# A change to a kernel

A Trainium2 kernel in Tile. Each change is traced through the code before it is run; then its result is given, and at the end why.

## The inputs

From the reference program:

~~~python
kernel_name = 'mk_decoder_preln_d1_seqx_r4_f31d9e'
~~~

The reference program's inputs, by name, type and shape:

~~~text
x: float32 [16, 128, 1024]
ctx_4096: float32 [16, 128, 1024]
L0_attn_Wqkv: float32 [1024, 768]
L0_attn_bqkv: float32 [768]
L0_attn_Wo: float32 [256, 1024]
L0_attn_bo: float32 [1024]
L0_xattn_Wq: float32 [512, 128]
L0_xattn_Wk: float32 [512, 128]
L0_xattn_Wv: float32 [512, 128]
L0_xattn_Wo: float32 [128, 512]
L0_xattn_bo: float32 [128]
L0_xattn_g: float32 [1, 128, 1]
L0_ffn_gate_Wq: int32 [2752, 512]
L0_ffn_up_Wq: int32 [2752, 512]
L0_ffn_down_Wq: int32 [1024, 1376]
L0_ffn_gate_scale: float32 [2752, 16]
L0_ffn_gate_zero: float32 [2752, 16]
L0_ffn_up_scale: float32 [2752, 16]
L0_ffn_up_zero: float32 [2752, 16]
L0_ffn_down_scale: float32 [1024, 43]
L0_ffn_down_zero: float32 [1024, 43]
~~~

## The kernel

This version passes the check below.

~~~python
import math
from collections import deque
from contextlib import ExitStack
import concourse.bass as bass
import concourse.tile as tile
from concourse import mybir
from concourse.bass import ds, ts
from concourse.masks import make_identity
from concourse._compat import with_exitstack
F32 = mybir.dt.float32
I32 = mybir.dt.int32
AF = mybir.ActivationFunctionType
ALU = mybir.AluOpType
AX = mybir.AxisListType
PSUM = bass.MemoryType.PSUM
P = 128
B, S, C = 16, 128, 1024
DH = C // 4
HEADS, DIM_HEAD = 8, 64
HIDDEN = HEADS * DIM_HEAD
INTER = 2752
GROUP = 64
EPS = 1e-5
CC = C // P
NB = C // P
TB = 512
BPT = TB // S
NT = B // BPT
JC = C // 2 // P
BLOCKS = [(b * 2 * P, min(P, (INTER - b * 2 * P) // 2)) for b in range(-(-INTER // (2 * P)))]
@with_exitstack
def decoder_layer(
    ctx: ExitStack,
    tc: tile.TileContext,
    x: bass.AP,
    cx: bass.AP,
    cxt: bass.AP,
    wqkv: bass.AP,
    bqk: bass.AP,
    bv: bass.AP,
    wo: bass.AP,
    bo: bass.AP,
    xwq: bass.AP,
    xwk: bass.AP,
    xwv: bass.AP,
    xwo: bass.AP,
    xbo: bass.AP,
    xg: bass.AP,
    gq: bass.AP,
    gsz: bass.AP,
    uq: bass.AP,
    usz: bass.AP,
    dq: bass.AP,
    dsz: bass.AP,
    out: bass.AP,
):
    nc = tc.nc
    const = ctx.enter_context(tc.tile_pool(name="const", bufs=1))
    xres = ctx.enter_context(tc.tile_pool(name="xres", bufs=1))
    stat = ctx.enter_context(tc.tile_pool(name="stat", bufs=1))
    small = ctx.enter_context(tc.tile_pool(name="small", bufs=4))
    ident = const.tile([P, P], F32, name="ident")
    make_identity(nc, ident)
    eps = const.tile([P, 1], F32, name="eps")
    nc.vector.memset(eps, EPS)
    X = [xres.tile([P, C], F32, name=f"X{b}", tag=f"X{b}") for b in range(B)]
    mv = stat.tile([P, B, 2], F32, name="mv")
    rstd = stat.tile([P, B], F32, name="rstd")
    def row_stats(b):
        st = small.tile([P, 2, 6], F32, name="bnst")
        for h in range(2):
            nc.vector.bn_stats(st[:, h, :], X[b][:, ts(h, 512)])
        nc.vector.bn_aggr(mv[:, b, :], st)
    def row_rstd(b0, n):
        r = rstd[:, ds(b0, n)]
        nc.scalar.activation(r, mv[:, ds(b0, n), 1], AF.Sqrt, bias=eps)
        nc.vector.reciprocal(r, r)
    def normalise(dst, src, b):
        nc.vector.tensor_scalar(
            dst, src, mv[:, b, 0:1], rstd[:, b : b + 1], ALU.subtract, ALU.mult
        )
    with (
        tc.tile_pool(name="a_w", bufs=1) as aw,
        tc.tile_pool(name="a_2", bufs=2) as a2,
        tc.tile_pool(name="a_ps", bufs=5, space=PSUM) as aps,
        tc.tile_pool(name="a_tr", bufs=3, space=PSUM) as atr,
    ):
        wqkv_sb = aw.tile([P, CC, 3 * DH], F32, name="wqkv_sb")
        wqkv_v = wqkv.rearrange("(cc p) f -> p cc f", p=P)
        wo_sb = aw.tile([P, DH // P, C], F32, name="wo_sb")
        bqk_sb = aw.tile([P, 4], F32, name="bqk_sb")
        bv_sb = aw.tile([P, DH], F32, name="bv_sb")
        bo_sb = aw.tile([P, C], F32, name="bo_sb")
        for b in range(BPT):
            nc.sync.dma_start(X[b], x[b])
        for c in range(0, CC, 2):
            nc.scalar.dma_start(wqkv_sb[:, c : c + 2, :], wqkv_v[:, c : c + 2, :])
        nc.scalar.dma_start(bqk_sb, bqk)
        nc.scalar.dma_start(bv_sb, bv.partition_broadcast(P).rearrange("p o f -> p (o f)"))
        nc.scalar.dma_start(bo_sb, bo.partition_broadcast(P).rearrange("p o f -> p (o f)"))
        nc.scalar.dma_start(wo_sb, wo.rearrange("(dc p) c -> p dc c", p=P))
        for b in range(BPT, B):
            nc.sync.dma_start(X[b], x[b])
        def project(t):
            bs = range(t * BPT, (t + 1) * BPT)
            for b in bs:
                row_stats(b)
            row_rstd(t * BPT, BPT)
            xnT = a2.tile([P, CC, TB], F32, name="xnT")
            for i, b in enumerate(bs):
                xn = a2.tile([P, C], F32, name="xn")
                normalise(xn, X[b], b)
                nc.gpsimd.tensor_tensor(X[b], X[b], bo_sb, ALU.add)
                for h in range(2):
                    tr = atr.tile([P, 4, P], F32, name="tr")
                    for j in range(4):
                        nc.tensor.transpose(tr[:, j, :], xn[:, ts(4 * h + j, P)], ident)
                    dst = xnT[:, ts(h, 4), ts(i, S)]
                    if h == 0:
                        nc.vector.tensor_copy(dst, tr)
                    else:
                        nc.scalar.copy(dst, tr)
            qkT = a2.tile([P, 4, TB], F32, name="qkT")
            for f in range(4):
                ps = aps.tile([P, TB], F32, name="mm")
                for c in range(CC):
                    nc.tensor.matmul(
                        ps,
                        wqkv_sb[:, c, ts(f, P)],
                        xnT[:, c, :],
                        start=(c == 0),
                        stop=(c == CC - 1),
                    )
                nc.scalar.activation(
                    qkT[:, f, :], ps, AF.Identity, bias=bqk_sb[:, f : f + 1]
                )
            v = a2.tile([P, BPT, DH], F32, name="v")
            for i in range(BPT):
                ps = aps.tile([P, DH], F32, name="mm")
                for c in range(CC):
                    nc.tensor.matmul(
                        ps,
                        xnT[:, c, ts(i, S)],
                        wqkv_sb[:, c, 2 * DH : 3 * DH],
                        start=(c == 0),
                        stop=(c == CC - 1),
                    )
                nc.vector.tensor_tensor(v[:, i, :], ps, bv_sb, ALU.add)
            return qkT, v
        def weigh(qkT):
            scale = 1.0 / math.sqrt(DH)
            ps = aps.tile([P, BPT, S], F32, name="mm")
            for i in range(BPT):
                for d in range(2):
                    nc.tensor.matmul(
                        ps[:, i, :],
                        qkT[:, d, ts(i, S)],
                        qkT[:, 2 + d, ts(i, S)],
                        start=(d == 0),
                        stop=(d == 1),
                    )
            nmax = small.tile([P, BPT], F32, name="nmax")
            nc.vector.tensor_reduce(nmax, ps, AX.X, ALU.max, negate=True)
            nc.vector.tensor_scalar(nmax, nmax, scale, None, ALU.mult)
            at = a2.tile([P, BPT, S], F32, name="at")
            den = small.tile([P, BPT], F32, name="den")
            for i in range(BPT):
                nc.scalar.activation(
                    at[:, i, :],
                    ps[:, i, :],
                    AF.Exp,
                    bias=nmax[:, i : i + 1],
                    scale=scale,
                    accum_out=den[:, i : i + 1],
                )
            nc.vector.reciprocal(den, den)
            nc.vector.tensor_tensor(
                at, at, den.unsqueeze(2).to_broadcast([P, BPT, S]), ALU.mult
            )
            return at
        def attend(t, at, v):
            tr = atr.tile([P, BPT, S], F32, name="tr")
            for i in range(BPT):
                nc.tensor.transpose(tr[:, i, :], at[:, i, :], ident)
            atT = a2.tile([P, BPT, S], F32, name="atT")
            nc.vector.tensor_copy(atT, tr)
            oT = a2.tile([P, 2, TB], F32, name="oT")
            for d in range(2):
                ps = aps.tile([P, BPT, S], F32, name="mm")
                for i in range(BPT):
                    nc.tensor.matmul(
                        ps[:, i, :], v[:, i, ts(d, P)], atT[:, i, :], start=True, stop=True
                    )
                nc.scalar.copy(oT[:, d, :], ps.rearrange("p i s -> p (i s)"))
            for i in range(BPT):
                b = t * BPT + i
                for h in range(2):
                    ps = aps.tile([P, 512], F32, name="mm")
                    for d in range(2):
                        nc.tensor.matmul(
                            ps,
                            oT[:, d, ts(i, S)],
                            wo_sb[:, d, ts(h, 512)],
                            start=(d == 0),
                            stop=(d == 1),
                        )
                    nc.vector.tensor_tensor(X[b][:, ts(h, 512)], ps, X[b][:, ts(h, 512)], ALU.add)
        qkv = project(0)
        for t in range(NT):
            qkT, v = qkv
            at = weigh(qkT)
            if t + 1 < NT:
                qkv = project(t + 1)
            attend(t, at, v)
            for b in range(t * BPT, (t + 1) * BPT):
                row_stats(b)
    row_rstd(0, B)
    with (
        tc.tile_pool(name="b_w", bufs=1) as bw,
        tc.tile_pool(name="b_1", bufs=1) as b1,
        tc.tile_pool(name="b_2", bufs=2) as b2,
        tc.tile_pool(name="b_3", bufs=3) as b3,
        tc.tile_pool(name="b_ps", bufs=4, space=PSUM) as bps,
        tc.tile_pool(name="b_k", bufs=1, space=PSUM) as bpk,
        tc.tile_pool(name="b_tr", bufs=2, space=PSUM) as btr,
    ):
        wq_sb = bw.tile([P, HIDDEN], F32, name="wq_sb")
        wk_sb = bw.tile([P, HIDDEN], F32, name="wk_sb")
        wv_sb = bw.tile([P, 4, S], F32, name="wv_sb")
        xwo_sb = bw.tile([P, 4, S], F32, name="xwo_sb")
        g_sb = bw.tile([P, HEADS, S], F32, name="g_sb")
        xbo_sb = bw.tile([P, 1], F32, name="xbo_sb")
        gs_sb = bw.tile([P, 1], F32, name="gs_sb")
        ones = bw.tile([P, P], F32, name="ones")
        nc.sync.dma_start(wk_sb, xwk)
        nc.sync.dma_start(wq_sb, xwq)
        nc.sync.dma_start(wv_sb, xwv.rearrange("(r p) s -> p r s", p=P))
        nc.sync.dma_start(xwo_sb, xwo.rearrange("(r p) o -> p r o", p=P))
        nc.sync.dma_start(xbo_sb, xbo)
        nc.sync.dma_start(gs_sb, xg)
        nc.vector.tensor_scalar(gs_sb, gs_sb, math.sqrt(S), None, ALU.mult)
        nc.vector.memset(ones, 1.0)
        tc.keep_in_program_order(nc.scalar.preload_act_table_set("natural_log_exp_and_others"))
        def mix_weights():
            D = DIM_HEAD
            for e in range(2):
                ps = bps.tile([P, 4, S], F32, name="mm")
                for r in range(4):
                    nc.tensor.matmul(
                        ps[:, r, :],
                        wv_sb[ts(e, D), r, :],
                        xwo_sb[ts(e, D), r, :],
                        start=True,
                        stop=True,
                    )
                dst = g_sb.rearrange("p (r e) o -> p e r o", e=2)[:, e]
                nc.scalar.mul(dst, ps, D**-0.5)
        pend = deque()
        def later(units, fn):
            pend.append([units, fn])
        def tick():
            for p in pend:
                p[0] -= 1
            due = [p for p in pend if p[0] <= 0]
            for p in due:
                pend.remove(p)
            for p in due:
                p[1]()
        def load_ctx(b):
            c = b3.tile([P, C], F32, name="cx")
            nc.sync.dma_start(c, cx[b])
            ct = b2.tile([P, NB, S], F32, name="cxt")
            nc.sync.dma_start(ct, cxt[b])
            return c, ct
        def key_unit(c_sb, oc, khT, ksum):
            ps = bpk.tile([P, 2, 512], F32, name="kps")
            for h in range(2):
                nc.tensor.matmul(
                    ps[:, h, :], wk_sb[:, ts(oc, P)], c_sb[:, ts(h, 512)], start=True, stop=True
                )
            nmax = small.tile([P, 1], F32, name="knmax")
            nc.vector.tensor_reduce(nmax, ps, AX.XY, ALU.max, negate=True)
            ke = b2.tile([P, 2, 512], F32, name="ke")
            nc.scalar.activation(ke, ps, AF.Exp, bias=nmax, accum_out=ksum[:, oc : oc + 1])
            def turn():
                kf = ke.rearrange("p h n -> p (h n)")
                for h in range(2):
                    tr = btr.tile([P, 4, P], F32, name="tr")
                    for j in range(4):
                        nc.tensor.transpose(tr[:, j, :], kf[:, ts(4 * h + j, P)], ident)
                    nc.scalar.copy(khT[:, ts(h, 4), ts(oc, P)], tr)
            later(2, turn)
        def query_unit(xn, nb, qs):
            ps = bps.tile([P, HEADS, DIM_HEAD], F32, name="mm")
            nc.tensor.matmul(
                ps.rearrange("p h d -> p (h d)"), xn[:, ts(nb, P)], wq_sb, start=True, stop=True
            )
            wide = [P, HEADS, DIM_HEAD]
            mx = small.tile([P, HEADS], F32, name="qmx")
            nc.vector.tensor_reduce(mx, ps, AX.X, ALU.max)
            qe = b3.tile(wide, F32, name="qe")
            nc.vector.tensor_tensor(qe, ps, mx.unsqueeze(2).to_broadcast(wide), ALU.subtract)
            nc.scalar.activation(qe, qe, AF.Exp)
            den = small.tile([P, HEADS], F32, name="qden")
            nc.vector.tensor_reduce(den, qe, AX.X, ALU.add)
            nc.vector.reciprocal(den, den)
            nc.gpsimd.tensor_tensor(qe, qe, den.unsqueeze(2).to_broadcast(wide), ALU.mult)
            def turn():
                qf = qe.rearrange("p h d -> p (h d)")
                tr = btr.tile([P, 4, P], F32, name="tr")
                for r in range(4):
                    nc.tensor.transpose(tr[:, r, :], qf[:, ts(r, P)], ident)
                nc.scalar.copy(qs[:, :, ts(nb, P)], tr)
            later(3, turn)
        def context(ct, khT, ksum, m_sb):
            ps = bps.tile([P, HIDDEN], F32, name="mm")
            for nb in range(NB):
                nc.tensor.matmul(
                    ps, ct[:, nb, :], khT[:, nb, :], start=(nb == 0), stop=(nb == NB - 1)
                )
            kc = b2.tile([P, HIDDEN], F32, name="kc")
            nc.scalar.copy(kc, ps)
            krec = small.tile([P, 4], F32, name="krec")
            nc.vector.reciprocal(krec, ksum)
            def mix():
                D = DIM_HEAD
                for q in range(2):
                    mp = bps.tile([P, 2, 2, S], F32, name="mm")
                    for i in range(2):
                        r = 2 * q + i
                        nc.tensor.matmul(
                            mp[:, i].rearrange("p e o -> p (e o)"),
                            kc[:, ts(r, P)],
                            g_sb[:, ts(r, 2), :].rearrange("p e o -> p (e o)"),
                            start=True,
                            stop=True,
                        )
                    for e in range(2):
                        half = ts(e, D)
                        nc.vector.tensor_tensor(
                            m_sb[half, ts(q, 2), :],
                            mp[half, :, e, :],
                            krec[half, ts(q, 2)].unsqueeze(2).to_broadcast([D, 2, S]),
                            ALU.mult,
                        )
            later(1, mix)
        def project_out(b, qs, m_sb):
            y = b2.tile([P, C], F32, name="y")
            sq = b2.tile([P, C], F32, name="sq")
            for h in range(2):
                ps = bps.tile([P, 512], F32, name="mm")
                for r in range(4):
                    nc.tensor.matmul(
                        ps, m_sb[:, r, :], qs[:, r, ts(h, 512)], start=(r == 0), stop=(r == 3)
                    )
                nc.scalar.activation(y[:, ts(h, 512)], ps, AF.Identity, bias=xbo_sb)
                nc.scalar.activation(sq[:, ts(h, 512)], ps, AF.Square, bias=xbo_sb)
            def norms():
                inv = b1.tile([P, C], F32, name="inv")
                for h in range(2):
                    ps = bps.tile([P, 512], F32, name="mm")
                    nc.tensor.matmul(ps, ones, sq[:, ts(h, 512)], start=True, stop=True)
                    nc.scalar.activation(inv[:, ts(h, 512)], ps, AF.Ln)
                nc.scalar.activation(inv, inv, AF.Exp, scale=-0.5)
                nc.vector.scalar_tensor_tensor(y, inv, 1e12, y, ALU.min, ALU.mult)
                nc.vector.scalar_tensor_tensor(X[b], y, gs_sb, X[b], ALU.mult, ALU.add)
                row_stats(b)
            later(2, norms)
        ctxs = [load_ctx(0), load_ctx(1)]
        mix_weights()
        for b in range(B):
            xn = b2.tile([P, C], F32, name="xn2")
            normalise(xn, X[b], b)
            khT = b1.tile([P, NB, HIDDEN], F32, name="khT")
            qs = b2.tile([P, 4, C], F32, name="qs")
            ksum = b2.tile([P, 4], F32, name="ksum")
            m_sb = b2.tile([P, 4, S], F32, name="m_sb")
            for oc in range(4):
                key_unit(ctxs[b][0], oc, khT, ksum)
                tick()
                query_unit(xn, 2 * oc, qs)
                tick()
                query_unit(xn, 2 * oc + 1, qs)
                tick()
            later(3, lambda a=(ctxs[b][1], khT, ksum, m_sb): context(*a))
            later(7, lambda a=(b, qs, m_sb): project_out(*a))
            if b + 2 < B:
                ctxs.append(load_ctx(b + 2))
        while pend:
            tick()
    row_rstd(0, B)
    with (
        tc.tile_pool(name="c_x", bufs=1) as cxp,
        tc.tile_pool(name="c_w", bufs=2) as cw,
        tc.tile_pool(name="c_st", bufs=2) as cst,
        tc.tile_pool(name="c_h", bufs=10) as ch,
        tc.tile_pool(name="c_sg", bufs=2) as csg,
        tc.tile_pool(name="c_gu", bufs=4, space=PSUM) as cgu,
        tc.tile_pool(name="c_o", bufs=4, space=PSUM) as cop,
    ):
        def unpack(raw, sz, dst_hi, dst_lo, w, shape):
            scale, zero = sz
            for dst, ops in (
                (dst_hi, (4, 15, ALU.logical_shift_right, ALU.bitwise_and)),
                (dst_lo, (15, None, ALU.bitwise_and)),
            ):
                nib = cst.tile([P, *shape], I32, name="nib", tag="nib")[:w]
                nc.vector.tensor_scalar(nib, raw, *ops)
                nc.vector.tensor_tensor(dst, nib, zero, ALU.subtract)
                nc.vector.tensor_tensor(dst, dst, scale, ALU.mult)
        def in_weights(q, szs, name, sub):
            blk, s = divmod(sub, 2)
            start, w = BLOCKS[blk]
            off = start + s * w
            raw = cst.tile([P, JC, P], I32, name="raw")[:, :, :w]
            nc.sync.dma_start(
                raw, q[:, ds(off, w)].rearrange("(jc p) f -> p jc f", p=P)
            )
            sz = cst.tile([P, JC, 2 * P], F32, name="sz")[:, :, : 2 * w]
            for g in range(4):
                rows = szs[:, ds(2 * off, 2 * w)].rearrange("(jc g) f -> g jc f", g=4)
                nc.sync.dma_start(
                    sz[ts(g, 32)], rows[g].partition_broadcast(32)
                )
            wt = cw.tile([P, 2, JC, P], F32, name=name)
            unpack(
                raw, (sz[:, :, :w], sz[:, :, w:]), wt[:, 0, :, :w], wt[:, 1, :, :w], P, [JC, w]
            )
            return wt
        def out_weights(blk, h, wt):
            start, w = BLOCKS[blk]
            raw = cst.tile([P, 512], I32, name="rawd", tag="raw")[:w]
            nc.sync.dma_start(raw, dq[ds(start // 2, w), ts(h, 512)])
            sz = cst.tile([P, 2, 512], F32, name="szd", tag="sz")[:w]
            for g in range(w // 32):
                row = dsz[start // GROUP + g, ts(h, 1024)].rearrange("(t f) -> t f", t=2)
                nc.sync.dma_start(sz[ts(g, 32)], row.partition_broadcast(32))
            unpack(
                raw, (sz[:, 0, :], sz[:, 1, :]), wt[:w, 0, ts(h, 512)], wt[:w, 1, ts(h, 512)],
                w, [512],
            )
        wg, wu, wd = {}, {}, {}
        def load_sub(sub):
            wg[sub] = in_weights(gq, gsz, "wg", sub)
            wu[sub] = in_weights(uq, usz, "wu", sub)
        def load_out(blk, h):
            if h == 0:
                wd[blk] = cw.tile([P, 2, C], F32, name="wd")
            out_weights(blk, h, wd[blk])
        xT = [cxp.tile([P, 2, JC, TB], F32, name=f"xT{t}", tag=f"xT{t}") for t in range(NT)]
        load_sub(0)
        for b in range(B):
            t, i = divmod(b, BPT)
            for n in range(2):
                xn = ch.tile([P, C // 2], F32, name="xn3", tag="h")
                normalise(xn, X[b].rearrange("p (j n) -> p n j", n=2)[:, n, :], b)
                tr = cop.tile([P, JC, P], F32, name="tr", tag="o")
                for j in range(JC):
                    nc.tensor.transpose(tr[:, j, :], xn[:, ts(j, P)], ident)
                dst = xT[t][:, n, :, ts(i, S)]
                if n == 0:
                    nc.vector.tensor_copy(dst, tr)
                else:
                    nc.scalar.copy(dst, tr)
        last = len(BLOCKS) - 1
        for blk, (start, w) in enumerate(BLOCKS):
            todo = {
                (0, 0): lambda: load_sub(2 * blk + 1),
                (0, 2): lambda: load_out(blk, 0) if blk == 0 else None,
                (0, 3): lambda: load_out(blk, 1) if blk == 0 else None,
                (1, 0): lambda: load_sub(2 * blk + 2) if blk < last else None,
                (2, 0): lambda: load_out(blk + 1, 0) if blk < last else None,
                (2, 1): lambda: load_out(blk + 1, 1) if blk < last else None,
            }
            hs = {}
            for s in range(2):
                for t in range(NT):
                    todo.get((s, t), lambda: None)()
                    sub = 2 * blk + s
                    pg = cgu.tile([P, TB], F32, name="pg", tag="gu")
                    pu = cgu.tile([P, TB], F32, name="pu", tag="gu")
                    for ps, wt in ((pg, wg[sub]), (pu, wu[sub])):
                        for k in range(2 * JC):
                            n, j = divmod(k, JC)
                            nc.tensor.matmul(
                                ps[:w],
                                wt[:, n, j, :w],
                                xT[t][:, n, j, :],
                                start=(k == 0),
                                stop=(k == 2 * JC - 1),
                            )
                    sg = csg.tile([P, TB], F32, name="sg")
                    nc.scalar.activation(sg[:w], pg[:w], AF.Silu)
                    h = ch.tile([P, TB], F32, name="h")
                    nc.vector.tensor_tensor(h[:w], sg[:w], pu[:w], ALU.mult)
                    hs[s, t] = h
            for t in range(NT):
                todo.get((2, t), lambda: None)()
                for i in range(BPT):
                    b = t * BPT + i
                    for c in range(2):
                        po = cop.tile([P, 512], F32, name="po", tag="o")
                        for s in range(2):
                            nc.tensor.matmul(
                                po,
                                hs[s, t][:w, ts(i, S)],
                                wd[blk][:w, s, ts(c, 512)],
                                start=(s == 0),
                                stop=(s == 1),
                            )
                        xb = X[b][:, ts(c, 512)]
                        nc.vector.tensor_tensor(xb, po, xb, ALU.add)
                    if blk == last:
                        nc.sync.dma_start(out[b], X[b])
def kernel(**inputs):
    import numpy as np
    import concourse.bacc as bacc
    from concourse.bass_utils import run_bass_kernel_spmd
    a = {k: np.asarray(v) for k, v in inputs.items()}
    order = np.concatenate(
        [start + s + 2 * np.arange(w) for start, w in BLOCKS for s in range(2)]
    )
    subs = [(start + s * w, w) for start, w in BLOCKS for s in range(2)]
    def scale_zero(scale, zero):
        sc, ze = scale[order].T, zero[order].T
        return np.concatenate([m[:, o : o + w] for o, w in subs for m in (sc, ze)], axis=1)
    n_down = INTER // GROUP
    down_sz = np.stack(
        [a["L0_ffn_down_scale"].T.reshape(n_down, 2, 512), a["L0_ffn_down_zero"].T.reshape(n_down, 2, 512)],
        axis=2,
    ).reshape(n_down, 2 * C)
    bqkv = a["L0_attn_bqkv"]
    data = {
        "x": a["x"],
        "cx": a["ctx_4096"],
        "cxt": a["ctx_4096"].transpose(0, 2, 1).reshape(B, NB, P, S).transpose(0, 2, 1, 3),
        "wqkv": a["L0_attn_Wqkv"],
        "bqk": bqkv[: 2 * DH].reshape(4, P).T,
        "bv": bqkv[2 * DH :].reshape(1, DH),
        "wo": a["L0_attn_Wo"],
        "bo": a["L0_attn_bo"].reshape(1, C),
        "xwq": a["L0_xattn_Wq"].T,
        "xwk": a["L0_xattn_Wk"].T,
        "xwv": a["L0_xattn_Wv"],
        "xwo": a["L0_xattn_Wo"].T,
        "xbo": a["L0_xattn_bo"].reshape(S, 1),
        "xg": a["L0_xattn_g"].reshape(S, 1),
        "gq": a["L0_ffn_gate_Wq"][order].T,
        "gsz": scale_zero(a["L0_ffn_gate_scale"], a["L0_ffn_gate_zero"]),
        "uq": a["L0_ffn_up_Wq"][order].T,
        "usz": scale_zero(a["L0_ffn_up_scale"], a["L0_ffn_up_zero"]),
        "dq": a["L0_ffn_down_Wq"].T,
        "dsz": down_sz,
    }
    nc = bacc.Bacc("TRN2", target_bir_lowering=False, num_devices=1)
    arrays, args = {}, []
    for name, v in data.items():
        v = np.ascontiguousarray(v)
        arrays[f"in_{name}"] = v
        args.append(
            nc.dram_tensor(f"in_{name}", v.shape, mybir.dt.from_np(v.dtype), kind="ExternalInput").ap()
        )
    res = nc.dram_tensor("out_0", (B, S, C), F32, kind="ExternalOutput").ap()
    with tile.TileContext(nc) as tc:
        decoder_layer(tc, *args, res)
    r = run_bass_kernel_spmd(nc, [arrays], core_ids=[0])
    return r.results[0]["out_0"]
~~~

## The check

Each version is built for the chip and then run in the instruction-level simulator with its race detector on. The run must end, and the outputs must be finite and agree with the reference within bounds. A version can fail by a data race, a semaphore race, a deadlock, NaN or inf, wrong values, a read of memory that it has not written, or a refusal by the build. The simulator fills memory that was never written with NaN and refuses most reads of bytes that still belong to an earlier tile. Tile gives a tile its slot at its first write; tiles of one tag take their slots in the order in which the code first writes them, while other ready work may be reordered; a deadlock over slots is found when the kernel is built. The race detector takes semaphore waits and drains, with what follows from them, as order. Queue order serves between TensorE's matmuls and transposes, except in the row-tile case below; on another engine it does not order a compute instruction's write after an earlier compute instruction's read, whatever the distance. It also counts as data races, when nothing orders them, two engines on one PSUM bank and 32-partition quadrant, reads included; two matmuls from different row tiles of one tiling mode into one bank and quadrant; and two Pool instructions in which different Q7 cores both read or both write the same 16 partitions, the cores being counted from each operand's start partition. A wait on an engine's compute instruction covers its earlier compute instructions. Most reads of SBUF or PSUM bytes last written under another tensor's name are refused, padding included.

## Change 1, to the kernel above

~~~diff
--- before.py
+++ after.py
@@ -27,6 +27,9 @@
 BPT = TB // S
 NT = B // BPT
 JC = C // 2 // P
+HB = B // 2
+GATE = (1, 5, 6, 7, 2, 3, 4)
+DOWN = (1, 2, 6, 5, 3, 7, 4)
 BLOCKS = [(b * 2 * P, min(P, (INTER - b * 2 * P) // 2)) for b in range(-(-INTER // (2 * P)))]
 @with_exitstack
 def decoder_layer(
@@ -63,7 +66,10 @@
     make_identity(nc, ident)
     eps = const.tile([P, 1], F32, name="eps")
     nc.vector.memset(eps, EPS)
-    X = [xres.tile([P, C], F32, name=f"X{b}", tag=f"X{b}") for b in range(B)]
+    X = [xres.tile([P, C], F32, name=f"X{b}", tag=f"X{b}") for b in range(HB)]
+    late = ExitStack()
+    xlate = late.enter_context(tc.tile_pool(name="xlate", bufs=1, side="right"))
+    X += [xlate.tile([P, C], F32, name=f"X{b}", tag=f"X{b}") for b in range(HB, B)]
     mv = stat.tile([P, B, 2], F32, name="mv")
     rstd = stat.tile([P, B], F32, name="rstd")
     def row_stats(b):
@@ -79,8 +85,94 @@
         nc.vector.tensor_scalar(
             dst, src, mv[:, b, 0:1], rstd[:, b : b + 1], ALU.subtract, ALU.mult
         )
+    pprep = late.enter_context(tc.tile_pool(name="p_w", bufs=8, side="right"))
+    praw = late.enter_context(tc.tile_pool(name="p_raw", bufs=2, side="right"))
+    psz = late.enter_context(tc.tile_pool(name="p_sz", bufs=1, side="right"))
+    dram = ctx.enter_context(tc.tile_pool(name="wdram", bufs=1, space=bass.MemoryType.DRAM))
+    wprep = {}
+    def load_raw(blk, mat, s):
+        start, w = BLOCKS[blk]
+        if mat == "d":
+            raw = praw.tile([P, 512], I32, name="raw")[:w]
+            nc.sync.dma_start(raw, dq[ds(start // 2, w), ts(s, 512)])
+            sz = psz.tile([P, 2, 512], F32, name="sz")[:w]
+            for g in range(w // 32):
+                row = dsz[start // GROUP + g, ts(s, 1024)].rearrange("(t f) -> t f", t=2)
+                nc.sync.dma_start(sz[ts(g, 32)], row.partition_broadcast(32))
+            return raw, sz[:, 0, :], sz[:, 1, :]
+        q, szs = (gq, gsz) if mat == "g" else (uq, usz)
+        off = start + s * w
+        raw = praw.tile([P, 512], I32, name="raw")[:, : JC * w]
+        raw = raw.rearrange("p (j f) -> p j f", j=JC)
+        nc.sync.dma_start(raw, q[:, ds(off, w)].rearrange("(jc p) f -> p jc f", p=P))
+        sz = psz.tile([P, 2, 512], F32, name="sz").rearrange("p t f -> p (t f)")
+        sz = sz[:, : JC * 2 * w].rearrange("p (j f) -> p j f", j=JC)
+        for g in range(4):
+            rows = szs[:, ds(2 * off, 2 * w)].rearrange("(jc g) f -> g jc f", g=4)
+            nc.sync.dma_start(sz[ts(g, 32)], rows[g].partition_broadcast(32))
+        return raw, sz[:, :, :w], sz[:, :, w:]
+    def prepare():
+        for blk, (start, w) in enumerate(BLOCKS):
+            for mat in "gud":
+                size = [w, 512] if mat == "d" else [P, JC * w]
+                def new():
+                    return pprep.tile([P, 512], F32, name="pw")[: size[0], : size[1]]
+                def shaped(t):
+                    return t if mat == "d" else t.rearrange("p (j f) -> p j f", j=JC)
+                A = {}
+                for s in range(2):
+                    raw, scale, zero = load_raw(blk, mat, s)
+                    for n, ops in enumerate(
+                        (
+                            (4, 15, ALU.logical_shift_right, ALU.bitwise_and),
+                            (15, None, ALU.bitwise_and),
+                        )
+                    ):
+                        nib = praw.tile([P, 512], I32, name="nib")[: size[0], : size[1]]
+                        nib = shaped(nib)
+                        nc.vector.tensor_scalar(nib, raw, *ops)
+                        a = A[(n, s) if mat == "d" else (s, n)] = new()
+                        nc.scalar.copy(shaped(a), nib)
+                        nc.gpsimd.tensor_tensor(shaped(a), shaped(a), zero, ALU.subtract)
+                        nc.gpsimd.tensor_tensor(shaped(a), shaped(a), scale, ALU.mult)
+                    yield
+                out = wprep[blk, mat] = dram.tile(
+                    [7, *size], F32, name=f"w{mat}{blk}", tag=f"w{mat}{blk}"
+                )
+                at = {q: i for i, q in enumerate(DOWN if mat == "d" else GATE)}
+                def store(q, t):
+                    nc.sync.dma_start(out[at[q]], t)
+                def comb(a, b, op):
+                    t = new()
+                    nc.gpsimd.tensor_tensor(t, a, b, op)
+                    return t
+                store(1, A[0, 0])
+                if mat == "d":
+                    t1 = comb(A[0, 1], A[0, 0], ALU.subtract)
+                    store(5, t1)
+                    t2 = comb(A[1, 1], t1, ALU.subtract)
+                    store(6, t2)
+                    store(7, comb(A[1, 1], A[0, 1], ALU.subtract))
+                    store(3, A[1, 1])
+                    store(4, comb(A[1, 0], t2, ALU.subtract))
+                    store(2, A[1, 0])
+                else:
+                    s1 = comb(A[1, 0], A[1, 1], ALU.add)
+                    store(5, s1)
+                    s2 = comb(s1, A[0, 0], ALU.subtract)
+                    store(6, s2)
+                    store(7, comb(A[0, 0], A[1, 0], ALU.subtract))
+                    store(4, A[1, 1])
+                    store(3, comb(A[0, 1], s2, ALU.subtract))
+                    store(2, A[0, 1])
+                yield
+    preparing = prepare()
+    def prep(n=1):
+        for _ in range(n):
+            next(preparing, None)
     with (
         tc.tile_pool(name="a_w", bufs=1) as aw,
+        tc.tile_pool(name="a_1", bufs=1) as a1,
         tc.tile_pool(name="a_2", bufs=2) as a2,
         tc.tile_pool(name="a_ps", bufs=5, space=PSUM) as aps,
         tc.tile_pool(name="a_tr", bufs=3, space=PSUM) as atr,
@@ -110,6 +202,7 @@
             for i, b in enumerate(bs):
                 xn = a2.tile([P, C], F32, name="xn")
                 normalise(xn, X[b], b)
+                prep()
                 nc.gpsimd.tensor_tensor(X[b], X[b], bo_sb, ALU.add)
                 for h in range(2):
                     tr = atr.tile([P, 4, P], F32, name="tr")
@@ -134,6 +227,7 @@
                 nc.scalar.activation(
                     qkT[:, f, :], ps, AF.Identity, bias=bqk_sb[:, f : f + 1]
                 )
+                prep()
             v = a2.tile([P, BPT, DH], F32, name="v")
             for i in range(BPT):
                 ps = aps.tile([P, DH], F32, name="mm")
@@ -162,7 +256,7 @@
             nmax = small.tile([P, BPT], F32, name="nmax")
             nc.vector.tensor_reduce(nmax, ps, AX.X, ALU.max, negate=True)
             nc.vector.tensor_scalar(nmax, nmax, scale, None, ALU.mult)
-            at = a2.tile([P, BPT, S], F32, name="at")
+            at = a1.tile([P, BPT, S], F32, name="at")
             den = small.tile([P, BPT], F32, name="den")
             for i in range(BPT):
                 nc.scalar.activation(
@@ -182,9 +276,9 @@
             tr = atr.tile([P, BPT, S], F32, name="tr")
             for i in range(BPT):
                 nc.tensor.transpose(tr[:, i, :], at[:, i, :], ident)
-            atT = a2.tile([P, BPT, S], F32, name="atT")
+            atT = a1.tile([P, BPT, S], F32, name="atT")
             nc.vector.tensor_copy(atT, tr)
-            oT = a2.tile([P, 2, TB], F32, name="oT")
+            oT = a1.tile([P, 2, TB], F32, name="oT")
             for d in range(2):
                 ps = aps.tile([P, BPT, S], F32, name="mm")
                 for i in range(BPT):
@@ -267,10 +361,10 @@
             for p in due:
                 p[1]()
         def load_ctx(b):
-            c = b3.tile([P, C], F32, name="cx")
-            nc.sync.dma_start(c, cx[b])
+            c = b2.tile([P, C], F32, name="cx")
+            nc.scalar.dma_start(c, cx[b])
             ct = b2.tile([P, NB, S], F32, name="cxt")
-            nc.sync.dma_start(ct, cxt[b])
+            nc.scalar.dma_start(ct, cxt[b])
             return c, ct
         def key_unit(c_sb, oc, khT, ksum):
             ps = bpk.tile([P, 2, 512], F32, name="kps")
@@ -318,7 +412,7 @@
                 nc.tensor.matmul(
                     ps, ct[:, nb, :], khT[:, nb, :], start=(nb == 0), stop=(nb == NB - 1)
                 )
-            kc = b2.tile([P, HIDDEN], F32, name="kc")
+            kc = b1.tile([P, HIDDEN], F32, name="kc")
             nc.scalar.copy(kc, ps)
             krec = small.tile([P, 4], F32, name="krec")
             nc.vector.reciprocal(krec, ksum)
@@ -345,8 +439,8 @@
                         )
             later(1, mix)
         def project_out(b, qs, m_sb):
-            y = b2.tile([P, C], F32, name="y")
-            sq = b2.tile([P, C], F32, name="sq")
+            y = b1.tile([P, C], F32, name="y")
+            sq = b1.tile([P, C], F32, name="sq")
             for h in range(2):
                 ps = bps.tile([P, 512], F32, name="mm")
                 for r in range(4):
@@ -356,13 +450,12 @@
                 nc.scalar.activation(y[:, ts(h, 512)], ps, AF.Identity, bias=xbo_sb)
                 nc.scalar.activation(sq[:, ts(h, 512)], ps, AF.Square, bias=xbo_sb)
             def norms():
-                inv = b1.tile([P, C], F32, name="inv")
                 for h in range(2):
                     ps = bps.tile([P, 512], F32, name="mm")
                     nc.tensor.matmul(ps, ones, sq[:, ts(h, 512)], start=True, stop=True)
-                    nc.scalar.activation(inv[:, ts(h, 512)], ps, AF.Ln)
-                nc.scalar.activation(inv, inv, AF.Exp, scale=-0.5)
-                nc.vector.scalar_tensor_tensor(y, inv, 1e12, y, ALU.min, ALU.mult)
+                    nc.scalar.activation(sq[:, ts(h, 512)], ps, AF.Ln)
+                nc.scalar.activation(sq, sq, AF.Exp, scale=-0.5)
+                nc.vector.scalar_tensor_tensor(y, sq, 1e12, y, ALU.min, ALU.mult)
                 nc.vector.scalar_tensor_tensor(X[b], y, gs_sb, X[b], ALU.mult, ALU.add)
                 row_stats(b)
             later(2, norms)
@@ -382,136 +475,201 @@
                 tick()
                 query_unit(xn, 2 * oc + 1, qs)
                 tick()
+                prep()
             later(3, lambda a=(ctxs[b][1], khT, ksum, m_sb): context(*a))
             later(7, lambda a=(b, qs, m_sb): project_out(*a))
             if b + 2 < B:
                 ctxs.append(load_ctx(b + 2))
         while pend:
             tick()
+    for _ in preparing:
+        pass
     row_rstd(0, B)
+    xt_late = dram.tile([2, 2, P, JC, TB], F32, name="xt_late", tag="xt_late")
+    x_late = dram.tile([HB, P, C], F32, name="x_late", tag="x_late")
+    def turned(b, pool, psum, put):
+        for n in range(2):
+            xn = pool.tile([P, C // 2], F32, name="xn3", tag="h")
+            normalise(xn, X[b].rearrange("p (j n) -> p n j", n=2)[:, n, :], b)
+            tr = psum.tile([P, JC, P], F32, name="tr", tag="o")
+            for j in range(JC):
+                nc.tensor.transpose(tr[:, j, :], xn[:, ts(j, P)], ident)
+            put(n, tr)
     with (
-        tc.tile_pool(name="c_x", bufs=1) as cxp,
-        tc.tile_pool(name="c_w", bufs=2) as cw,
-        tc.tile_pool(name="c_st", bufs=2) as cst,
-        tc.tile_pool(name="c_h", bufs=10) as ch,
-        tc.tile_pool(name="c_sg", bufs=2) as csg,
+        tc.tile_pool(name="d_x", bufs=4) as dx,
+        tc.tile_pool(name="d_ps", bufs=4, space=PSUM) as dps,
+    ):
+        for b in range(HB, B):
+            nc.sync.dma_start(x_late[b - HB], X[b])
+            half, i = divmod(b - HB, BPT)
+            def keep(n, tr):
+                t = dx.tile([P, JC, S], F32, name="xt")
+                if n == 0:
+                    nc.vector.tensor_copy(t, tr)
+                else:
+                    nc.scalar.copy(t, tr)
+                nc.sync.dma_start(xt_late[n, half][:, :, ts(i, S)], t)
+            turned(b, dx, dps, keep)
+    late.close()
+    with (
+        tc.tile_pool(name="c_x", bufs=1, reuse_waits="tile") as cxp,
+        tc.tile_pool(name="c_w", bufs=10, reuse_waits="tile") as cw,
+        tc.tile_pool(name="c_wd", bufs=5, reuse_waits="tile") as cwd,
+        tc.tile_pool(name="c_h", bufs=14, reuse_waits="tile") as ch,
+        tc.tile_pool(name="c_t", bufs=5, reuse_waits="tile") as ct,
         tc.tile_pool(name="c_gu", bufs=4, space=PSUM) as cgu,
         tc.tile_pool(name="c_o", bufs=4, space=PSUM) as cop,
     ):
-        def unpack(raw, sz, dst_hi, dst_lo, w, shape):
-            scale, zero = sz
-            for dst, ops in (
-                (dst_hi, (4, 15, ALU.logical_shift_right, ALU.bitwise_and)),
-                (dst_lo, (15, None, ALU.bitwise_and)),
-            ):
-                nib = cst.tile([P, *shape], I32, name="nib", tag="nib")[:w]
-                nc.vector.tensor_scalar(nib, raw, *ops)
-                nc.vector.tensor_tensor(dst, nib, zero, ALU.subtract)
-                nc.vector.tensor_tensor(dst, dst, scale, ALU.mult)
-        def in_weights(q, szs, name, sub):
-            blk, s = divmod(sub, 2)
-            start, w = BLOCKS[blk]
-            off = start + s * w
-            raw = cst.tile([P, JC, P], I32, name="raw")[:, :, :w]
-            nc.sync.dma_start(
-                raw, q[:, ds(off, w)].rearrange("(jc p) f -> p jc f", p=P)
-            )
-            sz = cst.tile([P, JC, 2 * P], F32, name="sz")[:, :, : 2 * w]
-            for g in range(4):
-                rows = szs[:, ds(2 * off, 2 * w)].rearrange("(jc g) f -> g jc f", g=4)
-                nc.sync.dma_start(
-                    sz[ts(g, 32)], rows[g].partition_broadcast(32)
+        steps = deque()
+        def down_steps(n):
+            for _ in range(min(n, len(steps))):
+                steps.popleft()()
+        def token_operands(ps):
+            T = {
+                q: cxp.tile([P, JC, TB], F32, name=f"T{q}", tag=f"T{q}") for q in range(1, 8)
+            }
+            b12 = cxp.tile([P, JC, TB], F32, name="b12", tag="b12")
+            blocks = {(0, 0): T[1], (1, 0): T[2], (0, 1): b12, (1, 1): T[3]}
+            if ps == 0:
+                for b in range(HB):
+                    half, i = divmod(b, BPT)
+                    def keep(n, tr):
+                        dst = blocks[n, half][:, :, ts(i, S)]
+                        if n == 0:
+                            nc.vector.tensor_copy(dst, tr)
+                        else:
+                            nc.scalar.copy(dst, tr)
+                    turned(b, ch, cop, keep)
+            else:
+                for k in ((0, 0), (0, 1), (1, 1), (1, 0)):
+                    nc.sync.dma_start(blocks[k], xt_late[k])
+            nc.vector.tensor_tensor(T[5], b12, T[1], ALU.subtract)
+            nc.vector.tensor_tensor(T[6], T[3], T[5], ALU.subtract)
+            nc.vector.tensor_tensor(T[7], T[3], b12, ALU.subtract)
+            nc.vector.tensor_tensor(T[4], T[2], T[6], ALU.subtract)
+            return T
+        def products(blk, mat, T, got):
+            w = BLOCKS[blk][1]
+            bank = {}
+            def temp(name):
+                return ct.tile([P, TB], F32, name=name, tag=name, bufs=2)[:w]
+            for i, q in enumerate(GATE):
+                wt = cw.tile([P, 512], F32, name="w")[:, : JC * w]
+                nc.sync.dma_start(wt, wprep[blk, mat][i])
+                wt = wt.rearrange("p (j f) -> p j f", j=JC)
+                first = {2: 1, 3: 5, 4: 7}.get(q, q)
+                if first == q:
+                    bank[q] = cgu.tile([P, TB], F32, name=f"p{q}", tag="gu")[:w]
+                ps = bank[first]
+                for j in range(JC):
+                    nc.tensor.matmul(
+                        ps,
+                        wt[:, j, :],
+                        T[q][:, j, :],
+                        start=(first == q and j == 0),
+                        stop=(q in (2, 6, 3, 4) and j == JC - 1),
+                        skip_group_check=True,
+                    )
+                if q == 1:
+                    p1 = temp("p1")
+                    nc.scalar.copy(p1, ps)
+                elif q == 6:
+                    u2 = temp("u2")
+                    nc.vector.tensor_tensor(u2, ps, p1, ALU.add)
+                    v = temp("v")
+                    nc.vector.tensor_tensor(v, bank[5], u2, ALU.add)
+                elif q == 7:
+                    got((1, 1), ps, v)
+                elif q == 2:
+                    got((0, 0), ps, None)
+                elif q == 3:
+                    got((0, 1), ps, u2)
+                elif q == 4:
+                    got((1, 0), ps, u2)
+                down_steps(2)
+        def down(blk, hs, ps):
+            w = BLOCKS[blk][1]
+            def comb(a, b, op):
+                t = ch.tile([P, TB], F32, name="hs", tag="h")[:w]
+                nc.gpsimd.tensor_tensor(t, a, b, op)
+                return t
+            L = {1: hs[0, 0], 2: hs[1, 0], 4: hs[1, 1]}
+            L[7] = comb(hs[0, 0], hs[0, 1], ALU.subtract)
+            L[5] = comb(hs[0, 1], hs[1, 1], ALU.add)
+            L[6] = comb(L[5], hs[0, 0], ALU.subtract)
+            L[3] = comb(hs[1, 0], L[6], ALU.subtract)
+            bank, wts = {}, {}
+            def step(k, q, i):
+                if i == 0:
+                    wts[q] = cwd.tile([P, 512], F32, name="wd")[:w]
+                    nc.sync.dma_start(wts[q], wprep[blk, "d"][k])
+                first = {2: 1, 3: 5, 4: 7}.get(q, q)
+                if first == q:
+                    bank[q, i] = cop.tile([P, 512], F32, name="po", tag="o")
+                po = bank[first, i]
+                nc.tensor.matmul(
+                    po,
+                    L[q][:, ts(i, S)],
+                    wts[q],
+                    start=(first == q),
+                    stop=(q in (2, 6, 3, 4)),
+                    skip_group_check=True,
                 )
-            wt = cw.tile([P, 2, JC, P], F32, name=name)
-            unpack(
-                raw, (sz[:, :, :w], sz[:, :, w:]), wt[:, 0, :, :w], wt[:, 1, :, :w], P, [JC, w]
-            )
-            return wt
-        def out_weights(blk, h, wt):
-            start, w = BLOCKS[blk]
-            raw = cst.tile([P, 512], I32, name="rawd", tag="raw")[:w]
-            nc.sync.dma_start(raw, dq[ds(start // 2, w), ts(h, 512)])
-            sz = cst.tile([P, 2, 512], F32, name="szd", tag="sz")[:w]
-            for g in range(w // 32):
-                row = dsz[start // GROUP + g, ts(h, 1024)].rearrange("(t f) -> t f", t=2)
-                nc.sync.dma_start(sz[ts(g, 32)], row.partition_broadcast(32))
-            unpack(
-                raw, (sz[:, 0, :], sz[:, 1, :]), wt[:w, 0, ts(h, 512)], wt[:w, 1, ts(h, 512)],
-                w, [512],
-            )
-        wg, wu, wd = {}, {}, {}
-        def load_sub(sub):
-            wg[sub] = in_weights(gq, gsz, "wg", sub)
-            wu[sub] = in_weights(uq, usz, "wu", sub)
-        def load_out(blk, h):
-            if h == 0:
-                wd[blk] = cw.tile([P, 2, C], F32, name="wd")
-            out_weights(blk, h, wd[blk])
-        xT = [cxp.tile([P, 2, JC, TB], F32, name=f"xT{t}", tag=f"xT{t}") for t in range(NT)]
-        load_sub(0)
-        for b in range(B):
-            t, i = divmod(b, BPT)
-            for n in range(2):
-                xn = ch.tile([P, C // 2], F32, name="xn3", tag="h")
-                normalise(xn, X[b].rearrange("p (j n) -> p n j", n=2)[:, n, :], b)
-                tr = cop.tile([P, JC, P], F32, name="tr", tag="o")
-                for j in range(JC):
-                    nc.tensor.transpose(tr[:, j, :], xn[:, ts(j, P)], ident)
-                dst = xT[t][:, n, :, ts(i, S)]
-                if n == 0:
-                    nc.vector.tensor_copy(dst, tr)
+                c0, c1 = ts(0, 512), ts(1, 512)
+                acc = {
+                    1: R2[i],
+                    2: X[i][:, c0],
+                    6: R2[i],
+                    5: X[BPT + i][:, c1],
+                    3: X[i][:, c1],
+                    7: X[BPT + i][:, c1],
+                    4: X[BPT + i][:, c0],
+                }[q]
+                if q == 1 and blk == 0:
+                    nc.vector.tensor_copy(acc, po)
                 else:
-                    nc.scalar.copy(dst, tr)
-        last = len(BLOCKS) - 1
-        for blk, (start, w) in enumerate(BLOCKS):
-            todo = {
-                (0, 0): lambda: load_sub(2 * blk + 1),
-                (0, 2): lambda: load_out(blk, 0) if blk == 0 else None,
-                (0, 3): lambda: load_out(blk, 1) if blk == 0 else None,
-                (1, 0): lambda: load_sub(2 * blk + 2) if blk < last else None,
-                (2, 0): lambda: load_out(blk + 1, 0) if blk < last else None,
-                (2, 1): lambda: load_out(blk + 1, 1) if blk < last else None,
-            }
-            hs = {}
-            for s in range(2):
-                for t in range(NT):
-                    todo.get((s, t), lambda: None)()
-                    sub = 2 * blk + s
-                    pg = cgu.tile([P, TB], F32, name="pg", tag="gu")
-                    pu = cgu.tile([P, TB], F32, name="pu", tag="gu")
-                    for ps, wt in ((pg, wg[sub]), (pu, wu[sub])):
-                        for k in range(2 * JC):
-                            n, j = divmod(k, JC)
-                            nc.tensor.matmul(
-                                ps[:w],
-                                wt[:, n, j, :w],
-                                xT[t][:, n, j, :],
-                                start=(k == 0),
-                                stop=(k == 2 * JC - 1),
-                            )
-                    sg = csg.tile([P, TB], F32, name="sg")
-                    nc.scalar.activation(sg[:w], pg[:w], AF.Silu)
-                    h = ch.tile([P, TB], F32, name="h")
-                    nc.vector.tensor_tensor(h[:w], sg[:w], pu[:w], ALU.mult)
-                    hs[s, t] = h
-            for t in range(NT):
-                todo.get((2, t), lambda: None)()
+                    nc.vector.tensor_tensor(acc, po, acc, ALU.add)
+            for k, q in enumerate(DOWN):
                 for i in range(BPT):
-                    b = t * BPT + i
-                    for c in range(2):
-                        po = cop.tile([P, 512], F32, name="po", tag="o")
-                        for s in range(2):
-                            nc.tensor.matmul(
-                                po,
-                                hs[s, t][:w, ts(i, S)],
-                                wd[blk][:w, s, ts(c, 512)],
-                                start=(s == 0),
-                                stop=(s == 1),
-                            )
-                        xb = X[b][:, ts(c, 512)]
-                        nc.vector.tensor_tensor(xb, po, xb, ALU.add)
-                    if blk == last:
-                        nc.sync.dma_start(out[b], X[b])
+                    steps.append(lambda a=(k, q, i): step(*a))
+            if blk < len(BLOCKS) - 1:
+                return
+            def finish(i):
+                for b, c in ((i, 1), (BPT + i, 0), (BPT + i, 1)):
+                    xb = X[b][:, ts(c, 512)]
+                    nc.vector.tensor_tensor(xb, xb, R2[i], ALU.add)
+                for b in (i, BPT + i):
+                    (nc.gpsimd if ps == 0 else nc.sync).dma_start(out[ps * HB + b], X[b])
+            for i in range(BPT):
+                steps.append(lambda i=i: finish(i))
+        for ps in range(2):
+            T = token_operands(ps)
+            if ps == 1:
+                X = [xres.tile([P, C], F32, name=f"X{b}", tag=f"X{b}") for b in range(HB)]
+                for b in range(HB):
+                    nc.gpsimd.dma_start(X[b], x_late[b])
+            R2 = [cxp.tile([P, 512], F32, name=f"R{i}", tag=f"R{i}") for i in range(BPT)]
+            for blk, (start, w) in enumerate(BLOCKS):
+                sg, hs = {}, {}
+                def gate(k, bank, add):
+                    t = sg[k] = ct.tile([P, TB], F32, name="sg")[:w]
+                    if add is None:
+                        nc.scalar.activation(t, bank, AF.Silu)
+                    else:
+                        nc.vector.tensor_tensor(t, bank, add, ALU.add)
+                        nc.scalar.activation(t, t, AF.Silu)
+                def up(k, bank, add):
+                    t = hs[k] = ch.tile([P, TB], F32, name="h", tag="h")[:w]
+                    if add is None:
+                        nc.vector.tensor_tensor(t, bank, sg[k], ALU.mult)
+                    else:
+                        nc.vector.tensor_tensor(t, bank, add, ALU.add)
+                        nc.gpsimd.tensor_tensor(t, t, sg[k], ALU.mult)
+                products(blk, "g", T, gate)
+                products(blk, "u", T, up)
+                down(blk, hs, ps)
+            if ps == 1:
+                down_steps(len(steps))
 def kernel(**inputs):
     import numpy as np
     import concourse.bacc as bacc
~~~

### Trace

1. The diff, hunk by hunk.
 - Constants: `HB`=8, orders `GATE` and `DOWN`.
 - `X` splits into 8 tiles in `xres` and 8 in `xlate` (right side).
 - New pools `p_w`, `p_raw`, `p_sz`, `wdram`; the generator `prepare` unpacks weights, combines them on Pool and stores seven pieces per (blk, mat) in DRAM.
 - Phase A: `prep()` calls; `at`, `atT`, `oT` become single-buffered.
 - Phase B: `cx` has two buffers and loads on the scalar queue; `kc`, `y`, `sq` are single; `inv` is folded into `sq`.
 - A bridge phase spills late X to `x_late` and its transposes to `xt_late`, then runs `late.close()`.
 - Phase C is rewritten as two passes of seven-product multiplication, with tags `T1..T7`, `b12`, `R0..R3`, `w`, `wd`, `h`, `sg`, `p1`, `u2`, `v`, PSUM tags `gu` and `o`, and a deque `steps`.

2. Does phase B fit? Bytes per partition:
 - Held outside: X 32768, right side 32768+16384+8192+4096 = 61440, const 544, stat 192, `small` about 1024. Sum 95968.
 - `b_w`: 8192+4096+64+512 = 12864.
 - `b_1`: khT 16384, kc 2048, y 4096, sq 4096 = 26624.
 - `b_2`: cx, cxt, ke and xn2 at 8192 each, qs 32768, m_sb 4096, ksum 64 = 69696.
 - `b_3`: 6144.

 The total is 211296 against about 208 KiB (what the Trainium skill's SBUF page leaves on trn2 after the descriptor scratch). It fits by about 1,500 bytes.

3. Does phase A fit? `a_w` 37920, `a_1` 8192, `a_2` 65536, plus 95968 gives 207616. It fits. Phase C holds 72+20+10+28+22 = 152 KiB beside about 34 KiB, well below.

4. Do the `p_w` slots run out? A gate matrix makes `A` four times, then s1, s2, the piece for 7 and the piece for 3: eight tiles for eight slots. The ninth belongs to the next matrix, and by then the stores of the first are already traced. The raw, nib and sz tiles are each read by instructions traced before the next allocation of their tag. No cycle.

5. Are the new Pool operands legal? `nc.gpsimd.tensor_tensor` takes `a`, `zero`, `scale`, `t`, `sg[k]` and `hs`, all SBUF. Every read of a bank is on `nc.vector` or `nc.scalar`. The nibble shift and mask write I32 to I32, and `nc.scalar.copy` converts afterwards. Legal.

6. Does folding `inv` into `sq` break phase B? The matmul reads `sq[:, ts(h, 512)]` before Ln overwrites that same half; the other half is untouched until its own matmul. Exp then runs in place and `y` is formed from it. Tile orders these through the tile. `norms` runs two ticks after its `project_out`, and the next `project_out` comes a whole iteration later, so single buffers suffice.

7. Does the product algebra hold? T5=b12−T1, T6=T3−T5, T7=T3−b12, T4=T2−T6; weights s1=A10+A11, s2=s1−A00, A00−A10, A01−s2. Bank 1 holds P1 then P1+P2, giving (0,0). u2=P6+p1 and v=P5+u2; P7+v gives (1,1); P5+P3+u2 gives (0,1); P7+P4+u2 gives (1,0). These are the four quadrants.

8. Do shared PSUM banks lose sums? Only q=1, 5, 6, 7 start a group, each in its own bank, and 2, 3, 4 continue banks 1, 5, 7 with `start=False`. By the skill's PSUM page, a matmul without the first flag adds where bits remain set. The copy into `p1` and the read of `bank[5]` are plain reads that change no bits. Three `gu` banks per call against four slots is workable.

9. How does `steps` drain? Each `products` call runs `down_steps(2)` seven times, so a block pops up to 28. `down` pushes 7×4 = 28.
 - Block 0, ps=0: the deque is empty, nothing pops; 28 are pushed at the end.
 - Block 5: pops block 4's 28, then pushes its own.
 - Block 10: pops block 9's 28, pushes 28 plus four `finish` steps.

 At the end of ps=0, 32 steps remain. The only full drain is `if ps == 1: down_steps(len(steps))`, so they pass into ps=1.

10. Which tiles do those 32 steps use? `step` reads `R2[i]` and `X[i]` when it is called. `down(blk, hs, ps)` binds `blk`, `hs`, `ps`, `L`, `bank` and `wts`, but neither `X` nor `R2`. Both names belong to `decoder_layer` and are looked up at call time. Before the first `products` call of ps=1, the loop runs `X = [xres.tile(...)]`, loads it from `x_late`, and runs `R2 = [cxp.tile(...)]`. The leftover steps therefore see the new tiles. The lambda default `a=(k, q, i)` freezes indices only.

11. First leftover step: blk=10, k=0, q=1, i=0. `acc` is the new `R2[0]`. The guard `if q == 1 and blk == 0` is false since blk is 10, so `nc.vector.tensor_tensor(acc, po, acc, ALU.add)` runs. Does anything write the new `R2[0]` earlier? The only writer without a read is the `tensor_copy` of blk 0, and ps=1's block 0 is pushed only after its own `products` calls. This instruction therefore reads the new R0 tile at its very first access. Its slot is the one buffer of tag `R0`, whose bytes were last written under the ps=0 tile. That is a read of memory never written under its name.

12. What would follow if the read were let through? The remaining steps add first-pass products into second-half `X`, and `finish` with ps=0 would store second-half `X` to `out[0..7]`. That is also wrong, but later.

13. Weighing: space, slots, algebra and bank sharing close. The binding of `R2` and `X` does not: on every schedule the first carried-over step reads an unwritten accumulator, before any output is compared. The forecast is a refused read of unwritten or previously owned memory; wrong values come second, should that read be tolerated.

Verdict before the run: it reads memory that it has not written, or goes out of bounds (chance of passing: 4 in 100).

### Result

The version read memory that it had not written, or went out of bounds.

~~~text
RuntimeError: Attempt to read data for sbuf tensor R0_10089 (id: 1849) accessed memory that's potentially conflicting with
  - R0_7719 (line 651, id: 1407)
~~~

## Trying a fix

Steps 9 to 11 found it: `R0_10089` is the second pass's `R2[0]`, read by a carried-over block 10 step, and `R0_7719` is the first pass's tile in that one slot. The guard `if ps == 1:` skips the drain. Binding alone would leave old `X` uses behind the new loads.

~~~diff
--- before.py
+++ after.py
@@ -669,6 +669,5 @@
                 products(blk, "u", T, up)
                 down(blk, hs, ps)
-            if ps == 1:
-                down_steps(len(steps))
+            down_steps(len(steps))
 def kernel(**inputs):
     import numpy as np
~~~

All 32 remaining steps, the four `finish` calls included, now run in each pass before `X` and `R2` are rebound, so block 0's `tensor_copy` first writes each new `R` tile. No tile is added; tags keep their order, and in each pass the drain opens and closes the four `o` banks in turn. The remaining risk is a fault in the second pass or in the final values, which the refused read hid. Chance of passing: 89 in 100.

The patched version passed the check.

The run confirms that draining 32 steps in each pass removes the refused read and that the outputs agree; the patched version was not run on a chip. The patch cures the fault but gives up issuing the steps left after block 10 among second-pass products. Binding `X` and `R2` in `down` is another place to mend it. "Binding alone would leave old `X` uses behind the new loads" holds for code order, and Tile may reorder other ready work.

## Why change 1 failed

By Python's rule a closure looks up an enclosing function's name when it is called, and by the check's rule most reads of bytes last written under another tile's name are refused. Before the change each product was added to `X[b]` at once and `X` was never rebound. A chip would be harmed too, by the code (not run): `finish` with ps=0 would send second-pass `X` to `out[0..7]`.

The trace in hindsight. The forecast was right. Steps 9 to 11 decided it, and they hold.

Step 8 has one false count: "Three `gu` banks per call against four slots". `first == q` holds for q = 1, 5, 6 and 7, so a call allocates four, as the step's own earlier sentence lists; the finding is untouched.

The space totals of steps 2 and 3 recount exactly. Step 12's second fault is real by the code, and the patched version lacks it, since first-pass `finish` runs before `X` is rebound. That version keeps the product scheme, PSUM grouping and pools unchanged and passes, which bears out the findings of steps 2 to 8 for the check.

To carry over. When work is queued as closures and drained in a later loop pass, count what is left at the pass boundary and list each name the closures look up at call time that the next pass rebinds to new tiles.
